# A change to a kernel

A Trainium2 kernel in raw Bass. Each change is traced through the code before it is run; then its result is given, and at the end why.

## The inputs

From the reference program:

~~~python
kernel_name = 'mk_gnn_ffn_d2_gnn_r8_57d61c'
~~~

The reference program's inputs, by name, type and shape:

~~~text
x: float32 [6250, 256]
src: int32 [100000]
dst: int32 [100000]
L0_gnn_W_l: float32 [256, 256]
L0_gnn_b_l: float32 [256]
L0_gnn_W_r: float32 [256, 256]
L0_gnn_b_r: float32 [256]
L0_gnn_att: float32 [4, 64]
L0_gnn_bias: float32 [256]
L0_ffn_sW1: float32 [256, 256]
L0_ffn_sb1: float32 [256]
L0_ffn_sW2: float32 [256, 128]
L0_ffn_sb2: float32 [128]
L0_ffn_sW3: float32 [128, 256]
L0_ffn_sb3: float32 [256]
L0_ffn_eW1: float32 [4, 256, 128]
L0_ffn_eb1: float32 [4, 128]
L0_ffn_eW2: float32 [4, 128, 64]
L0_ffn_eb2: float32 [4, 64]
L0_ffn_eW3: float32 [4, 64, 256]
L0_ffn_eb3: float32 [4, 256]
L0_ffn_gW: float32 [256, 4]
L0_ffn_gb: float32 [4]
L1_gnn_W_proj: float32 [256, 256]
L1_gnn_b_proj: float32 [256]
L1_gnn_W_l: float32 [256, 256]
L1_gnn_b_l: float32 [256]
L1_gnn_W_r: float32 [256, 256]
L1_gnn_gamma: float32 [256]
L1_gnn_beta: float32 [256]
L1_ffn_Wr: float32 [256, 8]
L1_ffn_W1s: float32 [256, 1024]
L1_ffn_b1s: float32 [1024]
L1_ffn_W2s: float32 [1024, 256]
L1_ffn_b2s: float32 [256]
L1_ffn_W1p: float32 [8, 256, 1024]
L1_ffn_b1p: float32 [8, 1024]
L1_ffn_W2p: float32 [8, 1024, 256]
L1_ffn_b2p: float32 [8, 256]
~~~

## The kernel

This version passes the check below. Parts that the changes do not touch are left out, as marked.

~~~python
from contextlib import ExitStack
import numpy as np
import concourse.bass as bass
from concourse import mybir
F32, I32 = mybir.dt.float32, mybir.dt.int32
ALU = mybir.AluOpType
ACT = mybir.ActivationFunctionType
AX = mybir.AxisListType
P = 128
N, E, F = 6250, 100000, 256
KF = F // P
H, C = 4, 64
NT = -(-N // P)
NP = NT * P
TAIL = N - (NT - 1) * P
T = 7
NB = 4
EP = 784
# ... lines 19 to 26 left out
TU = 7
NG = NT // TU
GW = TU * P // 2
assert CH * T == EP and CH % NB == 0 and NG * TU == NT and 0 < ELAST < EP
class Chain:
    def __init__(self, eng, sem):
        self.eng, self.sem, self.n, self.base = eng, sem, 0, 0
# ... lines 34 to 36 left out
    def wait(self):
        if isinstance(self.base, int) and self.base + self.n == 0:
            return
        self.eng.wait_ge(self.sem, self.base + self.n)
    def enter(self, i, per_trip):
        self.before, self.per_trip = self.base + self.n, per_trip
        self.base, self.n = self.before + i * per_trip, 0
    def leave(self, trips):
        assert self.n == self.per_trip, (self.n, self.per_trip)
        self.base, self.n = self.before + trips * self.per_trip, 0
def graph_block_kernel(nc, a, out, stage=9):
    ctx = ExitStack()
    with ctx:
        def dram(name, shape, dt=F32):
            return nc.dram_tensor(name, shape, dt, kind="Internal").ap()
        def sem(name):
            return ctx.enter_context(nc.semaphore(name))
        def sb(name, shape, dt=F32, c=ctx):
            return c.enter_context(nc.sbuf_tensor(name, shape, dt))
        def ps(name, shape, c):
            return c.enter_context(nc.psum_tensor(name, shape, F32))
# ... lines 58 to 64 left out
        X = sb("X", [P, NT, F])
        ident = sb("ident", [P, P])
        ones = sb("ones", [P, P])
# ... lines 68 to 73 left out
        keep, pen = sb("keep", [P, EP]), sb("pen", [P, EP])
        c_v, c_a, c_t, c_p = sem("dve_step"), sem("act_step"), sem("pe_step"), sem("pool_step")
        settle = sem("wait_stood_alone")
        loaded, stored = sem("loaded"), sem("stored")
        total = {"loaded": 0, "stored": 0, "v": 0, "a": 0, "t": 0, "p": 0}
        def load(eng, dst, src):
            eng.dma_start(dst, src).then_inc(loaded, 16)
            total["loaded"] += 16
        def store(eng, dst, src):
            eng.dma_start(dst, src).then_inc(stored, 16)
            total["stored"] += 16
        def chain(eng, s, key):
            c = Chain(eng, s)
            c.n = total[key]
            return c
        def alone(eng):
            eng.sem_inc(settle, 1)
        def prime(eng, *sems):
            for s in sems:
                eng.sem_inc(s, 1)
        def done(eng, s, n):
            eng.wait_ge(s, n + 1)
        def row(vec, n):
            return vec.rearrange("(a n) -> a n", a=1).broadcast_to([P, n])
# ... lines 98 to 100 left out
        with ExitStack() as c:
            node_b = sb("node_b", [P, NT, P], c=c)
            dst_f = sb("dst_f", [P, EP], c=c)
            rows = sb("rows", [P, 2, EP], c=c)
# ... lines 105 to 122 left out
            def _(pool):
# ... lines 124 to 130 left out
                nc.gpsimd.affine_select(out=ident[:, :], in_=ident[:, :], compare_op=ALU.not_equal, fill=1.0,
                                        base=0, pattern=[[-1, P]], channel_multiplier=1).then_inc(s_id, 1)
                nc.gpsimd.iota(node[:, :], [[P, NT]], base=0, channel_multiplier=1,
                               allow_small_or_imprecise_dtypes=True).then_inc(s_id, 1)
# ... lines 135 to 143 left out
            def _(pe):
                pe.wait_ge(s_id, 6)
                pe.wait_ge(s_dst, 2)
                nc.tensor.matmul(dlb[:, :], dl_col[:, 0:1].broadcast_to([P, P]), ident[:, :],
                                 start=True, stop=True).then_inc(c_t, 1)
                total["t"] = 1
            @block.vector
            def _(dve):
# ... lines 152 to 185 left out
                steps = [
# ... lines 187 to 194 left out
                    lambda: nc.vector.tensor_tensor(fb[:, :], fb[:, :], fa[:, :], ALU.mult),
                    lambda: nc.vector.tensor_scalar(fb[:, :], fb[:, :], float(P), None, ALU.add),
                    lambda: nc.vector.tensor_copy(idx_carry[:, :], fb[:, :]),
                ]
                for s in steps:
                    v.wait()
# ... lines 201 to 213 stand in the diff
                xt_ps = [ps(f"xt_ps{b}" + name, [P, 512], c) for b in range(2)]
                mm_ps = [ps(f"mm_ps{b}" + name, [P, 512], c) for b in range(2)]
                xt_ps0 = xt_ps[0]
                ex = ph(c, w, xt_ps0)
                block = c.enter_context(nc.Block())
                def xt_view(b):
                    return xt_ps[b][:, 0:F].rearrange("p (k n) -> p k n", k=KF)
                @block.sync
                def _(sp):
                    ex["loads"](sp)
                    if "rows" in ex:
                        ex["rows"](sp, s_use)
                @block.vector
                def _(dve):
# ... lines 228 to 244 left out
                    nc.vector.scalar_tensor_tensor(out=rstd[:, :], in0=tmp[:, :], scalar=0.25, in1=rstd[:, :],
                                                   op0=ALU.mult, op1=ALU.add).then_inc(s_var, 1)
                    dve.wait_ge(s_std, 1)
                    nc.vector.reciprocal(rstd[:, :], tmp[:, :]).then_inc(s_rstd, 1)
                    dve.wait_ge(s_rstd, 1)
                    with dve.Fori(0, NG) as g:
                        v.enter(g, TU * ex["steps"])
                        for j in range(TU):
                            t, b = g * TU + j, j % 2
                            done(dve, s_tp, t - 1 if j >= 2 else g * TU)
                            nc.vector.tensor_scalar(xn[:, b:b + 1, :], X[:, bass.ds(t, 1), :], mean[:, bass.ds(t, 1)],
                                                    rstd[:, bass.ds(t, 1)], ALU.subtract, ALU.mult).then_inc(s_xn, 1)
# ... lines 257 to 500 left out
            def _(pool):
                nc.gpsimd.affine_select(out=tri[:, :], in_=ones[:, :], compare_op=ALU.is_ge, fill=0.0,
                                        base=0, pattern=[[-1, P]], channel_multiplier=1).then_inc(s_cst, 1)
# ... lines 504 to 546 left out
            def _(act):
                act.wait_ge(s_cst, 3)
                nc.scalar.activation(wrow[:, :, :], mrow[:, :, :], ACT.Exp).then_inc(s_cst, 1)
            @block.sync
            def _(sp):
                sp.wait_ge(s_cst, 8)
                sp.wait_ge(c_v, total["v"])
                store(sp, soft_carry[0:P, :], crow[:, :])
                sp.wait_ge(stored, total["stored"])
        def group_loop(eng, trip):
            with eng.Fori(0, NG // 2) as i:
                trip(i * 2, 0)
                trip(i * 2 + 1, 1)
            assert NG % 2 == 1
            trip(NG - 1, 0)
# ... lines 562 to 567 left out
        with ExitStack() as c:
# ... lines 569 to 576 left out
            def _(sp):
                load(sp, bias[:, :], row(a["L0_gnn_bias"], F))
                def trip(g, b):
                    sp.wait_ge(s_mfree, g + 1)
                    for buf, tab in ((ol, own_l), (orr, own_r)):
                        sp.dma_start(buf[:, b, :, :], tab[:, bass.ds(g * TU, TU), :]).then_inc(s_own[b], 16)
                group_loop(sp, trip)
            @block.gpsimd
            def _(pool):
                def trip(g, b):
# ... lines 587 to 598 left out
            def _(act):
                def trip(g, b):
                    act.wait_ge(s_mexp_in, g + 1)
                    nc.scalar.activation(wexp[:, :, :, :], wexp[:, :, :, :], ACT.Exp).then_inc(s_mexp, 1)
                group_loop(act, trip)
            @block.vector
            def _(dve):
# ... lines 606 to 608 left out
                K = 22
                before = v.n
                def trip(g, b):
                    v.base, v.n = before + g * K, 0
                    fr, num = slice(0, F), lambda x: x[:, b, :, 0:F].rearrange("p t (h c) -> p t h c", h=H)
                    def step(ins):
                        v(ins)
                        v.wait()
# ... lines 617 to 631 left out
                    nc.vector.tensor_tensor(wexp[:, 2], self_l[:, :, :], mtop[:, :, :], ALU.subtract).then_inc(s_mexp_in, 1)
# ... lines 633 to 643 left out
                    xg = X[:, bass.ds(g * TU, TU), :]
                    step(nc.vector.tensor_tensor(xg, xg, bias[:, :].unsqueeze(1).broadcast_to([P, TU, F]), ALU.add))
                    step(nc.vector.tensor_tensor(ge[:, b, :, fr], ge[:, b, :, fr], gc[:, b, :, fr], ALU.add))
                    step(nc.vector.tensor_tensor(ge[:, b, :, fr], ge[:, b, :, fr], ol[:, b, :, fr], ALU.add))
                    step(nc.vector.tensor_tensor(xg, xg, ge[:, b, :, fr], ALU.add))
                    dve.sem_inc(s_mfree, 1)
                    assert v.n == K, v.n
                group_loop(dve, trip)
# ... lines 652 to 664 stand in the diff
                    if bias_in is not None:
                        if j == 0:
                            dve.wait_ge(loaded, total["loaded"])
                        nc.vector.tensor_tensor(gate[:, t, 0:ne], m, gb[:, 0:ne].unsqueeze(1), ALU.add).then_inc(s_use, 1)
                    else:
# ... lines 670 to 676 stand in the diff
                inner = ex["consume"]
                def consume(v, dve, mm, g, j, s_use):
                    s_gate_of[0] = s_use
# ... lines 680 to 686 stand in the diff
            s_z = sem(f"{name}_bias_zeroed")
            nr = ne + 1
            with ExitStack() as c:
                G = lambda n: sb(f"{name}_{n}", [P, NT, ne], c=c)
                pr, eq, s1, s2 = G("pr"), G("eq"), G("s1"), G("s2")
                R = lambda n: sb(f"{name}_{n}", [P, NT], c=c)
                r0, v1, v2, kk = R("r0"), R("v1"), R("v2"), R("kk")
                rank = sb(f"{name}_rank", [P, ne], c=c)
# ... lines 695 to 698 left out
                tp = ps(f"{name}_tp", [P, 512], c)
# ... lines 700 to 702 left out
                def _(pool):
                    nc.gpsimd.memset(bd[:, :, :], 0.0).then_inc(s_z, 1)
                    nc.gpsimd.iota(rank[:, :], [[-1, ne]], base=ne, channel_multiplier=0,
                                   allow_small_or_imprecise_dtypes=True).then_inc(s_z, 1)
# ... lines 707 to 714 left out
                def _(dve):
                    v = chain(dve, c_v, "v")
                    def step(ins):
                        v(ins)
                        v.wait()
                    g = gate[:, :, 0:ne]
                    wide = lambda x: x[:, :].unsqueeze(2).broadcast_to([P, NT, ne])
# ... lines 722 to 740 stand in the diff
                        step(nc.vector.memset(v1[:, :], 1.0))
                    step(nc.vector.tensor_tensor(r0[:, :], v1[:, :], v2[:, :], ALU.add))
                    step(nc.vector.reciprocal(r0[:, :], r0[:, :]))
                    step(nc.vector.tensor_tensor(s1[:, :, :], s1[:, :, :], wide(v1), ALU.mult))
                    step(nc.vector.tensor_tensor(s2[:, :, :], s2[:, :, :], wide(v2), ALU.mult))
                    step(nc.vector.tensor_tensor(s1[:, :, :], s1[:, :, :], s2[:, :, :], ALU.add))
# ... lines 747 to 749 left out
                    before, K = v.n, 2
                    prime(dve, s_bu)
                    def trip(k, b):
# ... lines 753 to 756 left out
                        xg = X[:, bass.ds(k * TU, TU), :]
                        v(nc.vector.tensor_tensor(xg, xg, bp[:, :, :], ALU.add))
                        dve.sem_inc(s_bu, 1)
# ... lines 760 to 762 left out
                def _(act):
                    act.wait_ge(s_ex, 1)
                    nc.scalar.activation(pr[:, :, :], pr[:, :, :], ACT.Exp).then_inc(s_exd, 1)
                    if soft_top:
                        act.wait_ge(s_ex, 2)
                        nc.scalar.activation(v2[:, :], v2[:, :], ACT.Exp).then_inc(s_exd, 1)
                    def trip(k, b):
                        act.wait_ge(s_tp, k + 1)
                        nc.scalar.activation(wts[:, b, :], tp[0:TU * nr, 0:P], ACT.Copy).then_inc(s_wt, 1)
                    group_loop(act, trip)
                @block.tensor
                def _(pe):
                    pe.wait_ge(loaded, total["loaded"])
                    def trip(k, b):
                        pe.wait_ge(c_v, total["v_before_bias"] + k * 2 + 1)
                        alone(pe)
                        nc.tensor.transpose(tp[0:TU * nr, 0:P], stage_w[:, b, :], ident[:, :]).then_inc(s_tp, 1)
# ... lines 780 to 790 left out
        with ExitStack() as c:
            NETS = [(2, P)] + [(1, 64)] * 4
            w1 = [sb(f"f0w1_{n}", [P, KF, ch * P], c=c) for n, (ch, _) in enumerate(NETS)]
            w2 = [sb(f"f0w2_{n}", [P, ch, h2], c=c) for n, (ch, h2) in enumerate(NETS)]
            w3 = [sb(f"f0w3_{n}", [h2, F], c=c) for n, (_, h2) in enumerate(NETS)]
            NB1 = 2 + 4 + 1 + 4
            brow, bcol = sb("f0brow", [NB1, P], c=c), sb("f0bcol", [P, NB1], c=c)
# ... lines 798 to 801 left out
            yp = ps("f0y", [P, TU, F], c)
            block = c.enter_context(nc.Block())
            A = [(n, hf, ch) for n, (chs, _) in enumerate(NETS) for hf in range(2) for ch in range(chs)]
# ... lines 805 to 824 left out
            def _(pool):
                nc.gpsimd.memset(brow[:, :], 0.0).then_inc(s_bt, 1)
# ... lines 827 to 914 left out
            def loads(sp):
                load(sp, wn[:, :, :], a["L1_gnn_W_proj"].rearrange("(o p) i -> p o i", p=P))
                for b in range(2):
                    sp.dma_start(bias[:, b * P:(b + 1) * P], row(a["L1_gnn_b_proj"][b * P:(b + 1) * P], P)).then_inc(s_xst[b], 16)
# ... lines 919 to 1035 left out
            def _(sp):
                sp.wait_ge(s_mc, 5)
                store(sp, max_carry[0:P, :], crow[:, :])
                sp.wait_ge(stored, total["stored"])
# ... lines 1040 to 1045 left out
        with ExitStack() as c:
# ... lines 1047 to 1062 left out
                def trip(g, b):
                    sp.wait_ge(s_fr, g + 1)
                    sp.dma_start(ox[:, b, :, :], own_x[:, bass.ds(g * TU, TU), :]).then_inc(s_ow[b], 16)
# ... lines 1066 to 1127 left out
            def _(act):
# ... lines 1129 to 1133 left out
                def trip(g, b):
                    for j in range(TU):
# ... lines 1136 to 1142 left out
                        for o in range(KF):
                            m = nc.scalar.activation(XT[:, o, bass.ds(t * P, P)], ob[q][:, o * P:(o + 1) * P], ACT.Relu,
                                                     bias=bl[:, o:o + 1])
# ... lines 1146 to 1151 left out
        with ExitStack() as c:
# ... lines 1153 to 1160 left out
            def _(sp):
                with nc.allow_non_contiguous_dma(reason="256 values each"):
                    load(sp, gm[:, :], a["L1_gnn_gamma"].rearrange("(k p) -> p k", p=P))
                    load(sp, bt[:, :], a["L1_gnn_beta"].rearrange("(k p) -> p k", p=P))
# ... lines 1165 to 1191 left out
            def _(dve):
# ... lines 1193 to 1203 left out
                dve.wait_ge(loaded, total["loaded"])
# ... lines 1205 to 1208 left out
                    v.wait()
                nc.vector.tensor_tensor(shf[:, :], bt[:, :], shf[:, :], ALU.subtract).then_inc(s_bp, 1)
                with dve.Fori(0, NG) as g:
                    for j in range(TU):
                        t, q = g * TU + j, j % 2
                        done(dve, s_nt, t + 1)
                        xt = X[:, bass.ds(t, 1), :]
# ... lines 1216 to 1339 stand in the diff
        with nc.Block() as block:
            @block.sync
            def _(sp):
                sp.dma_start(out[0:(NT - 1) * P, :].rearrange("(t p) f -> p t f", p=P), X[:, 0:NT - 1, :]).then_inc(s_out, 16)
                sp.dma_start(out[(NT - 1) * P:N, :], X[0:TAIL, NT - 1, :]).then_inc(s_out, 16)
                sp.wait_ge(s_out, 32)
_INS = ["x", "src", "dst",
# ... lines 1347 to 1367 left out
~~~

## The check

Each version is built for the chip and then run in the instruction-level simulator with its race detector on. The run must end, and the outputs must be finite and agree with the reference within bounds. A version can fail by a data race, a semaphore race, a deadlock, NaN or inf, wrong values, a read of memory that it has not written, or a refusal by the build. The simulator fills memory that was never written with NaN and refuses most reads of bytes that still belong to an earlier tile.

## Change 1, to the kernel above

~~~diff
--- before.py
+++ after.py
@@ -201,13 +201,14 @@
                     v(s())
                 v.wait()
                 total["v"] = v.n
-        def norm_phase(name, width, tokens, ph):
+        def norm_phase(name, width, tokens, ph, keep=None):
             s_var, s_std, s_rstd = sem(f"{name}_var_ready"), sem(f"{name}_std_ready"), sem(f"{name}_rstd_ready")
             s_xn, s_tp, s_ev = sem(f"{name}_xn_ready"), sem(f"{name}_transposed"), sem(f"{name}_xT_ready")
             s_xt, s_mm, s_use = sem(f"{name}_xT_kept"), sem(f"{name}_product"), sem(f"{name}_product_used")
             with ExitStack() as c:
                 st6 = sb("st6" + name, [P, NT, 6], c=c)
-                mean, rstd, tmp = (sb(n + name, [P, NT], c=c) for n in ("mean", "rstd", "tmp"))
+                mean, rstd = keep or (sb(n + name, [P, NT], c=c) for n in ("mean", "rstd"))
+                tmp = sb("tmp" + name, [P, NT], c=c)
                 xn = sb("xn" + name, [P, 2, F], c=c)
                 xts = sb("xts" + name, [P, 2, KF, P], c=c)
                 w = sb("w" + name, [P, KF, width], c=c)
@@ -652,13 +653,30 @@
                 total["v"] = before + NG * K
         XT = sb("XT", [P, KF, NP])
         gate = sb("gate", [P, NT, 8])
-        def gated(name, ne, w_in, bias_in):
+        def top_two(step, pr, eq, sels, vals, r0, kk, rank, ne):
+            wide = lambda x: x[:, :].unsqueeze(2).broadcast_to([P, NT, ne])
+            rk = rank[:, :].unsqueeze(1).broadcast_to([P, NT, ne])
+            step(nc.vector.tensor_reduce(r0[:, :], pr[:, :, :], AX.X, ALU.add))
+            step(nc.vector.reciprocal(r0[:, :], r0[:, :]))
+            step(nc.vector.tensor_tensor(pr[:, :, :], pr[:, :, :], wide(r0), ALU.mult))
+            for val, sel in zip(vals, sels):
+                step(nc.vector.tensor_reduce(val[:, :], pr[:, :, :], AX.X, ALU.max))
+                step(nc.vector.tensor_tensor(eq[:, :, :], pr[:, :, :], wide(val), ALU.is_equal))
+                step(nc.vector.tensor_tensor(eq[:, :, :], eq[:, :, :], rk, ALU.mult))
+                step(nc.vector.tensor_reduce(kk[:, :], eq[:, :, :], AX.X, ALU.max))
+                step(nc.vector.tensor_tensor(sel[:, :, :], rk, wide(kk), ALU.is_equal))
+                step(nc.vector.scalar_tensor_tensor(out=pr[:, :, :], in0=sel[:, :, :], scalar=-2.0, in1=pr[:, :, :],
+                                                    op0=ALU.mult, op1=ALU.add))
+        def gated(name, ne, w_in, bias_in, keep=None, more=None):
             def build(c, w, bank):
                 gb = sb(f"{name}_gb", [P, 8], c=c)
+                pool_more, sp_more = more(c) if more else (None, None)
                 def loads(sp):
                     load(sp, w[:, :, :], w_in.rearrange("(k p) n -> p k n", p=P))
                     if bias_in is not None:
                         load(sp, gb[:, 0:ne], row(bias_in, ne))
+                    if sp_more:
+                        sp_more(sp)
                 def consume(v, dve, mm, g, j, s_use):
                     t = bass.ds(g * TU + j, 1)
                     m = mm[:, 0:ne].unsqueeze(1)
@@ -670,7 +688,10 @@
                         nc.vector.tensor_scalar(gate[:, t, 0:ne], m, 1.0, None, ALU.mult).then_inc(s_use, 1)
                 def last(v, dve):
                     done(dve, s_gate_of[0], NT)
-                return {"loads": loads, "consume": consume, "steps": 0, "last": last}
+                ex = {"loads": loads, "consume": consume, "steps": 0, "last": last}
+                if pool_more:
+                    ex["pool"] = pool_more
+                return ex
             s_gate_of = [None]
             def with_use(c, w, bank):
                 ex = build(c, w, bank)
@@ -680,7 +701,7 @@
                     inner(v, dve, mm, g, j, s_use)
                 ex["consume"] = consume
                 return ex
-            norm_phase(name, ne, XT, with_use)
+            norm_phase(name, ne, XT, with_use, keep)
         def route_phase(name, ne, soft_top, out_bias):
             s_ex, s_exd = sem(f"{name}_exponents_ready"), sem(f"{name}_exp_ready")
             s_tp, s_wt, s_bm, s_bu = (sem(f"{name}_{n}") for n in ("weights_transposed", "weightsT_ready", "bias_product", "bias_used"))
@@ -722,19 +743,8 @@
                     step(nc.vector.tensor_reduce(r0[:, :], g, AX.X, ALU.max))
                     nc.vector.tensor_tensor(pr[:, :, :], g, wide(r0), ALU.subtract).then_inc(s_ex, 1)
                     dve.wait_ge(s_exd, 1)
-                    step(nc.vector.tensor_reduce(r0[:, :], pr[:, :, :], AX.X, ALU.add))
-                    step(nc.vector.reciprocal(r0[:, :], r0[:, :]))
-                    step(nc.vector.tensor_tensor(pr[:, :, :], pr[:, :, :], wide(r0), ALU.mult))
                     dve.wait_ge(s_z, 2)
-                    rk = rank[:, :].unsqueeze(1).broadcast_to([P, NT, ne])
-                    for val, sel in ((v1, s1), (v2, s2)):
-                        step(nc.vector.tensor_reduce(val[:, :], pr[:, :, :], AX.X, ALU.max))
-                        step(nc.vector.tensor_tensor(eq[:, :, :], pr[:, :, :], wide(val), ALU.is_equal))
-                        step(nc.vector.tensor_tensor(eq[:, :, :], eq[:, :, :], rk, ALU.mult))
-                        step(nc.vector.tensor_reduce(kk[:, :], eq[:, :, :], AX.X, ALU.max))
-                        step(nc.vector.tensor_tensor(sel[:, :, :], rk, wide(kk), ALU.is_equal))
-                        step(nc.vector.scalar_tensor_tensor(out=pr[:, :, :], in0=sel[:, :, :], scalar=-2.0, in1=pr[:, :, :],
-                                                            op0=ALU.mult, op1=ALU.add))
+                    top_two(step, pr, eq, (s1, s2), (v1, v2), r0, kk, rank, ne)
                     if soft_top:
                         nc.vector.tensor_tensor(v2[:, :], v2[:, :], v1[:, :], ALU.subtract).then_inc(s_ex, 1)
                         dve.wait_ge(s_exd, 2)
@@ -1216,124 +1226,371 @@
                         nc.vector.tensor_tensor(xt, xt, nb_[q][:, 0:F].unsqueeze(1), ALU.add).then_inc(s_nu, 1)
                 done(dve, s_nu, NT)
                 total["v"] = v.n
-        gated("gate1", 8, a["L1_ffn_Wr"], None)
-        route_phase("route1", 8, False, (a["L1_ffn_b2p"], a["L1_ffn_b2s"]))
         NE, FH = 8, 1024
         NF = FH // P
-        s_wl = [sem("expert_weights_landed0"), sem("expert_weights_landed1")]
-        s_h, s_hr, s_h2, s_y, s_yu, s_be = (sem(n) for n in ("hidden_product", "hidden_ready", "hidden_used", "expert_out_ready",
-                                                             "expert_out_used", "expert_bias_step"))
+        ST = 2 * P
+        MT = -(-(2 * NP + NE * (ST - 1)) // ST)
+        ET = -(-NP // ST)
+        assert MT % 2 == 1 and NP < 2 ** 24
+        slot_x, slot_y = dram("slot_x", (MT * ST, F)), dram("slot_y", (MT * ST, F))
+        bias_tab = dram("bias_tab", (NE, P, NF))
+        pos = [sb(f"slot{k}", [P, NT], I32) for k in range(2)]
+        wsel = [sb(f"weight{k}", [P, NT]) for k in range(2)]
+        tile_e = sb("tile_e", [P, MT], I32)
+        sbcol = sb("sbcol", [P, NF])
+        mean1, rstd1 = sb("mean1", [P, NT]), sb("rstd1", [P, NT])
+        s_zr, s_zf = sem("slot_zeros_ready"), sem("slots_zeroed")
+        def zero_slots(c):
+            zt = sb("slot_zeros", [P, 6, F], c=c)
+            def pool_(pool):
+                nc.gpsimd.memset(zt[:, :, :], 0.0).then_inc(s_zr, 1)
+            def sp_(sp):
+                sp.wait_ge(s_zr, 1)
+                view = slot_x.rearrange("(p q) f -> p q f", p=P)
+                for q in range(0, MT * ST // P, 6):
+                    sp.dma_start(view[:, q:q + 6, :], zt[:, :, :]).then_inc(s_zf, 16)
+            assert MT * ST // P % 6 == 0
+            return pool_, sp_
+        gated("gate1", 8, a["L1_ffn_Wr"], None, keep=(mean1, rstd1), more=zero_slots)
+        s_sh, s_shr, s_sh2, s_sy, s_syu = (sem(n) for n in ("shared_hidden_product", "shared_hidden_ready", "shared_hidden_used",
+                                                            "shared_out_ready", "shared_out_used"))
+        class Shared:
+            def __init__(self, c, tag):
+                self.w1 = sb("shw1" + tag, [P, KF, FH], c=c)
+                self.w2 = sb("shw2" + tag, [P, NF, F], c=c)
+                self.ht = sb("shht" + tag, [P, 2, 2 * GW], c=c)
+                self.hp = [ps(f"shh{b}" + tag, [P, 2, 512], c) for b in range(1)]
+                self.yp = ps("shy" + tag, [P, TU, F], c)
+                self.h_at = lambda f, hf: self.hp[0][:, hf, 0:GW]
+            def loads(self, sp):
+                load(sp, self.w1[:, :, :], a["L1_ffn_W1s"].rearrange("(k p) n -> p k n", p=P))
+                load(sp, self.w2[:, :, :], a["L1_ffn_W2s"].rearrange("(k p) n -> p k n", p=P))
+            def pe(self, pe, g0, g1):
+                with pe.Fori(g0, g1) as g:
+                    for f in range(NF + 1):
+                        if f < NF:
+                            for hf in range(2):
+                                done(pe, s_shr, (g * NF + f) * 2 + hf - 1 if f or hf else g * NF * 2)
+                                for k in range(KF):
+                                    m = nc.tensor.matmul(self.h_at(f, hf), self.w1[:, k, f * P:(f + 1) * P],
+                                                         XT[:, k, bass.ds(g * (2 * GW) + hf * GW, GW)],
+                                                         start=(k == 0), stop=(k == KF - 1))
+                                m.then_inc(s_sh, 1)
+                        if f >= 1:
+                            q = f - 1
+                            done(pe, s_shr, (g * NF + q + 1) * 2)
+                            if q == 0:
+                                done(pe, s_syu, g)
+                            for j in range(TU):
+                                m = nc.tensor.matmul(self.yp[:, j, :], self.ht[:, q % 2, j * P:(j + 1) * P], self.w2[:, q, :],
+                                                     start=(q == 0 and j % 2 == 0),
+                                                     stop=(q == NF - 1 and (j % 2 == 1 or j == TU - 1)))
+                            m.then_inc(s_sh2 if q < NF - 1 else s_sy, 1)
+            def act(self, act, g0, g1):
+                with act.Fori(g0, g1) as g:
+                    for f in range(NF):
+                        for hf in range(2):
+                            done(act, s_sh, (g * NF + f) * 2 + hf + 1)
+                            if f >= 2:
+                                done(act, s_sh2, g * (NF - 1) + f - 1)
+                            elif f == 0:
+                                done(act, s_sh2, g * (NF - 1))
+                            else:
+                                done(act, s_sy, g)
+                            nc.scalar.activation(self.ht[:, f % 2, hf * GW:(hf + 1) * GW], self.h_at(f, hf),
+                                                 ACT.Gelu, bias=sbcol[:, f:f + 1]).then_inc(s_shr, 1)
+            def dve(self, dve, v, g):
+                done(dve, s_sy, g + 1)
+                xg = X[:, g * TU:(g + 1) * TU, :]
+                v.wait()
+                nc.vector.tensor_tensor(xg, xg, self.yp[:, :, :], ALU.add).then_inc(s_syu, 1)
+                done(dve, s_syu, g + 1)
+        G0 = 4
+        s_rt, s_rte = sem("routing_step"), sem("gates_exp_ready")
+        s_nr, s_pi, s_sc = sem("normalized_rows_ready"), sem("slot_index_ready"), [sem("rows_scattered0"), sem("rows_scattered1")]
         with ExitStack() as c:
-            w1 = sb("f1w1", [P, 2, KF, FH], c=c)
-            w2 = sb("f1w2", [P, 2, NF, F], c=c)
+            sh = Shared(c, "a")
             brow, bcol = sb("f1brow", [(NE + 1) * NF, P], c=c), sb("f1bcol", [P, (NE + 1) * NF], c=c)
-            bcur = sb("f1bcur", [P, 2, NF], c=c)
-            ht = sb("f1ht", [P, 2, 2 * GW], c=c)
-            hp = [ps(f"f1h{b}", [P, 2, 512], c) for b in range(2)]
-            yp = ps("f1y", [P, TU, F], c)
+            b2s = sb("f1b2s", [P, F], c=c)
+            low = sb("low", [P, P], c=c)
+            G = lambda n: sb(f"r1_{n}", [P, NT, NE], c=c)
+            pr, eq, s1, s2, sel, tot, rk_ = G("pr"), G("eq"), G("s1"), G("s2"), G("sel"), G("tot"), G("rk")
+            incl = sb("r1_incl", [P, NE, NT], c=c)
+            R = lambda n: sb(f"r1_{n}", [P, NT], c=c)
+            r0, v1, v2, kk, onest = R("r0"), R("v1"), R("v2"), R("kk"), R("ones")
+            rank = sb("r1_rank", [P, NE], c=c)
+            thr, cmp_ = sb("r1_thr", [P, ET], c=c), sb("r1_cmp", [P, NE, ET], c=c)
+            ntl, tend, base = (sb(f"r1_{n}", [P, NE], c=c) for n in ("ntl", "tend", "base"))
+            tno, tcm, tex = sb("r1_tno", [P, MT], c=c), sb("r1_tcm", [P, MT, NE], c=c), sb("r1_tex", [P, MT], c=c)
+            xrow = sb("r1_xrow", [P, 2, TU, F], c=c)
+            pi = sb("r1_pi", [P, 2, 2, TU], I32, c=c)
+            rp = ps("r1_rp", [P, 2, 512], c)
             block = c.enter_context(nc.Block())
-            def experts(eng, one):
-                one(0, 0)
-                with eng.Fori(0, NE // 2) as i:
-                    one(i * 2 + 1, 1)
-                    one(i * 2 + 2, 0)
             @block.sync
             def _(sp):
+                sh.loads(sp)
                 load(sp, brow[0:NF, :], a["L1_ffn_b1s"].rearrange("(c p) -> c p", p=P))
                 load(sp, brow[NF:, :], a["L1_ffn_b1p"].rearrange("e (c p) -> (e c) p", p=P))
-                def weights(e, b):
-                    if isinstance(e, int):
-                        s1, s2 = a["L1_ffn_W1s"], a["L1_ffn_W2s"]
-                    else:
-                        sp.wait_ge(s_y, e * NG)
-                        s1 = a["L1_ffn_W1p"][bass.ds(e - 1, 1)].rearrange("e k n -> (e k) n")
-                        s2 = a["L1_ffn_W2p"][bass.ds(e - 1, 1)].rearrange("e k n -> (e k) n")
-                    sp.dma_start(w1[:, b], s1.rearrange("(k p) n -> p k n", p=P)).then_inc(s_wl[b], 16)
-                    sp.dma_start(w2[:, b], s2.rearrange("(k p) n -> p k n", p=P)).then_inc(s_wl[b], 16)
-                experts(sp, weights)
+                load(sp, b2s[:, :], row(a["L1_ffn_b2s"], F))
+                sp.wait_ge(s_rt, 7)
+                store(sp, bias_tab.rearrange("e p c -> p e c"), bcol[:, NF:].rearrange("p (e c) -> p e c", e=NE))
+                sp.wait_ge(stored, total["stored"])
+            @block.gpsimd
+            def _(pool):
+                for out_, pat, b_ in ((rank[:, :], [[-1, NE]], NE), (thr[:, :], [[ST, ET]], 0), (tno[:, :], [[1, MT]], 0)):
+                    nc.gpsimd.iota(out_, pat, base=b_, channel_multiplier=0, allow_small_or_imprecise_dtypes=True).then_inc(s_rt, 1)
+                nc.gpsimd.affine_select(out=low[:, :], in_=ones[:, :], compare_op=ALU.is_gt, fill=0.0,
+                                        base=0, pattern=[[1, P]], channel_multiplier=-1).then_inc(s_rt, 1)
+                nc.gpsimd.memset(onest[:, :], 1.0).then_inc(s_rt, 1)
+                pool.wait_ge(s_zf, 16 * (MT * ST // P // 6))
+                pool.wait_ge(s_rt, 11)
+                def trip(g, b):
+                    pool.wait_ge(s_nr, g + 1)
+                    alone(pool)
+                    for k in range(2):
+                        nc.gpsimd.tensor_copy(pi[:, b, k, :], pos[k][:, bass.ds(g * TU, TU)]).then_inc(s_pi, 1)
+                    pool.wait_ge(s_pi, 2 * (g + 1))
+                    alone(pool)
+                    for j in range(TU):
+                        for k in range(2):
+                            pool.indirect_dma_start(slot_x, bass.IndirectOffsetOnAxis(pi[:, b, k, j:j + 1], 0),
+                                                    xrow[:, b, j, :], None).then_inc(s_sc[b], 16)
+                group_loop(pool, trip)
+                for b in range(2):
+                    pool.wait_ge(s_sc[b], 32 * TU * ((NG + 1 - b) // 2))
             @block.tensor
             def _(pe):
                 pe.wait_ge(loaded, total["loaded"])
-                pe.sem_inc(s_y, NG)
-                nc.tensor.transpose(hp[0][:, 0, 0:(NE + 1) * NF], brow[:, :], ident[0:(NE + 1) * NF, 0:(NE + 1) * NF]).then_inc(s_be, 1)
-                pe.wait_ge(s_be, 2)
-                prime(pe, s_h, s_h2)
-                def expert(e, b):
-                    pe.wait_ge(s_wl[b], 16 * (e - b + 2))
-                    alone(pe)
-                    with pe.Fori(0, NG) as g:
-                        n = e * NG + g
-                        for f in range(NF + 1):
-                            if f < NF:
-                                done(pe, s_hr, n * NF + f - 1 if f else n * NF)
-                                for hf in range(2):
-                                    for k in range(KF):
-                                        m = nc.tensor.matmul(hp[f % 2][:, hf, 0:GW], w1[:, b, k, f * P:(f + 1) * P],
-                                                             XT[:, k, bass.ds(g * (2 * GW) + hf * GW, GW)],
-                                                             start=(k == 0), stop=(k == KF - 1))
-                                m.then_inc(s_h, 1)
-                            if f >= 1:
-                                q = f - 1
-                                done(pe, s_hr, n * NF + q + 1)
-                                if q == 0:
-                                    done(pe, s_yu, n)
-                                for j in range(TU):
-                                    m = nc.tensor.matmul(yp[:, j, :], ht[:, q % 2, j * P:(j + 1) * P], w2[:, b, q, :],
-                                                         start=(q == 0 and j % 2 == 0),
-                                                         stop=(q == NF - 1 and (j % 2 == 1 or j == TU - 1)))
-                                m.then_inc(s_h2 if q < NF - 1 else s_y, 1)
-                experts(pe, expert)
+                nb1 = (NE + 1) * NF
+                pe.wait_ge(s_rt, 5)
+                nc.tensor.transpose(rp[:, 0, 0:nb1], brow[:, :], ident[0:nb1, 0:nb1]).then_inc(s_rt, 1)
+                prime(pe, s_sh, s_sh2, s_sy)
+                pe.wait_ge(s_rt, 7)
+                sh.pe(pe, 0, 1)
+                pe.wait_ge(s_rt, 9)
+                nc.tensor.matmul(rp[:, 0, 0:NT * NE], low[:, :], sel[:, :, :].rearrange("p t e -> p (t e)"), start=True, stop=True)
+                nc.tensor.matmul(rp[:, 1, 0:NT * NE], ones[:, :], sel[:, :, :].rearrange("p t e -> p (t e)"),
+                                 start=True, stop=True).then_inc(s_rt, 1)
+                sh.pe(pe, 1, G0)
             @block.scalar
             def _(act):
-                act.wait_ge(s_be, 1)
-                nc.scalar.activation(bcol[:, :], hp[0][:, 0, 0:(NE + 1) * NF], ACT.Copy).then_inc(s_be, 1)
-                act.wait_ge(s_be, 2)
-                prime(act, s_hr)
-                def expert(e, b):
-                    if isinstance(e, int):
-                        nc.scalar.activation(bcur[:, b, :], bcol[:, 0:NF], ACT.Copy).then_inc(s_be, 1)
-                    else:
-                        act.wait_ge(s_hr, e * NG * NF + 1)
-                        alone(act)
-                        nc.scalar.activation(bcur[:, b, :], bcol[:, bass.ds(e * NF, NF)], ACT.Copy).then_inc(s_be, 1)
-                    act.wait_ge(s_be, e + 3)
-                    alone(act)
-                    with act.Fori(0, NG) as g:
-                        n = e * NG + g
-                        for f in range(NF):
-                            done(act, s_h, n * NF + f + 1)
-                            if f >= 2:
-                                done(act, s_h2, n * (NF - 1) + f - 1)
-                            elif f == 0:
-                                done(act, s_h2, n * (NF - 1))
-                            else:
-                                act.wait_ge(s_y, NG + n)
-                            nc.scalar.activation(ht[:, f % 2, :].rearrange("p (a n) -> p a n", a=2), hp[f % 2][:, :, 0:GW],
-                                                 ACT.Gelu, bias=bcur[:, b, f:f + 1]).then_inc(s_hr, 1)
-                experts(act, expert)
+                act.wait_ge(s_rt, 6)
+                nc.scalar.activation(sbcol[:, :], rp[:, 0, 0:NF], ACT.Copy).then_inc(s_rte, 1)
+                nc.scalar.activation(bcol[:, :], rp[:, 0, 0:(NE + 1) * NF], ACT.Copy).then_inc(s_rt, 1)
+                prime(act, s_shr)
+                act.wait_ge(s_rt, 8)
+                nc.scalar.activation(pr[:, :, :], pr[:, :, :], ACT.Exp).then_inc(s_rte, 1)
+                sh.act(act, 0, G0)
             @block.vector
             def _(dve):
                 v = chain(dve, c_v, "v")
-                prime(dve, s_yu)
-                before, K = v.n, TU
-                def expert(e, b):
-                    with dve.Fori(0, NG) as g:
-                        n = e * NG + g
-                        v.base, v.n = before + n * K, 0
-                        dve.wait_ge(s_y, NG + n + 1)
+                def step(ins):
+                    v(ins)
+                    v.wait()
+                prime(dve, s_syu)
+                g = gate[:, :, 0:NE]
+                wide = lambda x: x[:, :].unsqueeze(2).broadcast_to([P, NT, NE])
+                step(nc.vector.tensor_reduce(r0[:, :], g, AX.X, ALU.max))
+                dve.wait_ge(s_rt, 7)
+                nc.vector.tensor_tensor(pr[:, :, :], g, wide(r0), ALU.subtract).then_inc(s_rt, 1)
+                dve.wait_ge(s_rte, 2)
+                top_two(step, pr, eq, (s1, s2), (v1, v2), r0, kk, rank, NE)
+                step(nc.vector.tensor_tensor(r0[:, :], v1[:, :], v2[:, :], ALU.add))
+                step(nc.vector.reciprocal(r0[:, :], r0[:, :]))
+                step(nc.vector.tensor_tensor(wsel[0][:, :], v1[:, :], r0[:, :], ALU.mult))
+                step(nc.vector.tensor_tensor(wsel[1][:, :], v2[:, :], r0[:, :], ALU.mult))
+                nc.vector.tensor_tensor(sel[:, :, :], s1[:, :, :], s2[:, :, :], ALU.add).then_inc(s_rt, 1)
+                dve.wait_ge(s_rt, 10)
+                pe_view = lambda k: rp[:, k, 0:NT * NE].rearrange("p (t e) -> p t e", e=NE)
+                step(nc.vector.tensor_copy(tot[:, :, :], pe_view(1)))
+                for e in range(NE):
+                    v(nc.vector.tensor_tensor_scan(incl[:, e, :], onest[:, :], tot[:, :, e], 0.0, ALU.mult, ALU.add))
+                v.wait()
+                step(nc.vector.tensor_tensor(cmp_[:, :, :], incl[:, :, NT - 1:NT].broadcast_to([P, NE, ET]),
+                                             thr[:, :].unsqueeze(1).broadcast_to([P, NE, ET]), ALU.is_gt))
+                step(nc.vector.tensor_reduce(ntl[:, :], cmp_[:, :, :], AX.X, ALU.add))
+                step(nc.vector.tensor_tensor_scan(tend[:, :], onest[:, 0:NE], ntl[:, :], 0.0, ALU.mult, ALU.add))
+                step(nc.vector.tensor_tensor(base[:, :], tend[:, :], ntl[:, :], ALU.subtract))
+                step(nc.vector.tensor_scalar(base[:, :], base[:, :], float(ST), None, ALU.mult))
+                step(nc.vector.tensor_tensor(rk_[:, :, :], pe_view(0), tot[:, :, :], ALU.subtract))
+                step(nc.vector.tensor_tensor(rk_[:, :, :], rk_[:, :, :], incl[:, :, :].rearrange("p e t -> p t e"), ALU.add))
+                step(nc.vector.tensor_tensor(rk_[:, :, :], rk_[:, :, :], base[:, :].unsqueeze(1).broadcast_to([P, NT, NE]), ALU.add))
+                for k, s in enumerate((s1, s2)):
+                    step(nc.vector.tensor_tensor(s[:, :, :], s[:, :, :], rk_[:, :, :], ALU.mult))
+                    step(nc.vector.tensor_reduce(r0[:, :], s[:, :, :], AX.X, ALU.add))
+                    step(nc.vector.tensor_copy(pos[k][:, :], r0[:, :]))
+                step(nc.vector.tensor_tensor(tcm[:, :, :], tend[:, :].unsqueeze(1).broadcast_to([P, MT, NE]),
+                                             tno[:, :].unsqueeze(2).broadcast_to([P, MT, NE]), ALU.is_le))
+                step(nc.vector.tensor_reduce(tex[:, :], tcm[:, :, :], AX.X, ALU.add))
+                step(nc.vector.tensor_scalar(tex[:, :], tex[:, :], float(NE - 1), None, ALU.min))
+                step(nc.vector.tensor_copy(tile_e[:, :], tex[:, :]))
+                dve.sem_inc(s_rt, 1)
+                def rows(g):
+                    b = g % 2
+                    if g >= 2:
+                        dve.wait_ge(s_sc[b], 32 * TU * (g // 2))
+                    xg = X[:, g * TU:(g + 1) * TU, :]
+                    cols = slice(g * TU, (g + 1) * TU)
+                    for j in range(TU):
+                        t = g * TU + j
+                        v(nc.vector.tensor_scalar(xrow[:, b, j, :], X[:, t, :], mean1[:, t:t + 1], rstd1[:, t:t + 1],
+                                                  ALU.subtract, ALU.mult))
+                    v.wait()
+                    dve.sem_inc(s_nr, 1)
+                    step(nc.vector.tensor_tensor(xg, xg, b2s[:, :].unsqueeze(1).broadcast_to([P, TU, F]), ALU.add))
+                dve.wait_ge(loaded, total["loaded"])
+                for g in range(NG):
+                    rows(g)
+                    if g % 2 == 1 or g == NG - 1:
+                        sh.dve(dve, v, g // 2 if g < NG - 1 else G0 - 1)
+                total["v"] = v.n
+        s_wl = [sem("expert_weights_landed0"), sem("expert_weights_landed1")]
+        s_ys = [sem("expert_rows_stored0"), sem("expert_rows_stored1")]
+        s_xtp, s_xts, s_h, s_hr, s_h2, s_y, s_yr = (sem(n) for n in (
+            "slot_x_transposed", "slot_xT_ready", "hidden_product", "hidden_ready", "hidden_used", "expert_out_ready", "expert_rows_ready"))
+        with ExitStack() as c:
+            w1, w2 = sb("ew1", [P, 2, KF, FH], c=c), sb("ew2", [P, 2, NF, F], c=c)
+            b1, b2 = sb("eb1", [P, 2, NF], c=c), sb("eb2", [P, 2, F], c=c)
+            xs, xt = sb("xs", [P, 2, 2, F], c=c), sb("xt", [P, 2, KF, ST], c=c)
+            ht = sb("eht", [P, 2, ST], c=c)
+            yr = sb("yr", [P, 2, 2, F], c=c)
+            hp = [ps(f"eh{b}", [P, 512], c) for b in range(2)]
+            yp = [ps(f"ey{b}", [P, 2, F], c) for b in range(2)]
+            tp = [ps(f"etp{b}", [P, KF, ST], c) for b in range(2)]
+            slots = slot_x.rearrange("(n q p) f -> n p q f", p=P, q=2)
+            slots_y = slot_y.rearrange("(n q p) f -> n p q f", p=P, q=2)
+            block = c.enter_context(nc.Block())
+            PER = 16 * 5
+            def tiles(eng, one):
+                with eng.Fori(0, MT // 2) as i:
+                    one(i * 2, 0)
+                    one(i * 2 + 1, 1)
+                one(MT - 1, 0)
+            @block.sync
+            def _(sp):
+                def one(n, b):
+                    done(sp, s_y, n - 1 if b or isinstance(n, int) else n)
+                    e = sp.value_load(tile_e[0:1, bass.ds(n, 1)], min_val=0, max_val=NE - 1)
+                    for dst, src in ((w1[:, b], a["L1_ffn_W1p"][bass.ds(e, 1)].rearrange("e (k p) n -> p (e k) n", p=P)),
+                                     (w2[:, b], a["L1_ffn_W2p"][bass.ds(e, 1)].rearrange("e (k p) n -> p (e k) n", p=P)),
+                                     (b1[:, b], bias_tab[bass.ds(e, 1)].rearrange("e p c -> (e p) c")),
+                                     (b2[:, b], a["L1_ffn_b2p"][bass.ds(e, 1)].broadcast_to([P, F])),
+                                     (xs[:, b], slots[bass.ds(n, 1)].rearrange("n p q f -> (n p) q f"))):
+                        sp.dma_start(dst, src).then_inc(s_wl[b], 16)
+                tiles(sp, one)
+            @block.tensor
+            def _(pe):
+                prime(pe, s_y, s_h, s_h2, s_xtp)
+                def one(n, b):
+                    pe.wait_ge(s_wl[b], (PER // 2) * (n - b + 2))
+                    for q in range(2):
+                        for k in range(KF):
+                            m = nc.tensor.transpose(tp[b][:, k, q * P:(q + 1) * P], xs[:, b, q, k * P:(k + 1) * P], ident[:, :])
+                    m.then_inc(s_xtp, 1)
+                    done(pe, s_xts, n + 1)
+                    for f in range(NF + 1):
+                        if f < NF:
+                            done(pe, s_hr, n * NF + f - 1 if f else n * NF)
+                            for k in range(KF):
+                                m = nc.tensor.matmul(hp[f % 2][:, 0:ST], w1[:, b, k, f * P:(f + 1) * P], xt[:, b, k, :],
+                                                     start=(k == 0), stop=(k == KF - 1))
+                            m.then_inc(s_h, 1)
+                        if f >= 1:
+                            q = f - 1
+                            done(pe, s_hr, n * NF + q + 1)
+                            if q == 0:
+                                done(pe, s_yr, n - 1 if b or isinstance(n, int) else n)
+                            for j in range(2):
+                                m = nc.tensor.matmul(yp[b][:, j, :], ht[:, q % 2, j * P:(j + 1) * P], w2[:, b, q, :],
+                                                     start=(q == 0 and j == 0), stop=(q == NF - 1 and j == 1))
+                            m.then_inc(s_h2 if q < NF - 1 else s_y, 1)
+                tiles(pe, one)
+            @block.scalar
+            def _(act):
+                prime(act, s_hr)
+                def one(n, b):
+                    act.wait_ge(s_wl[b], (PER // 2) * (n - b + 2))
+                    for f in range(NF):
+                        done(act, s_h, n * NF + f + 1)
+                        if f >= 2:
+                            done(act, s_h2, n * (NF - 1) + f - 1)
+                        elif f == 0:
+                            done(act, s_h2, n * (NF - 1))
+                        else:
+                            done(act, s_y, n)
+                        nc.scalar.activation(ht[:, f % 2, :], hp[f % 2][:, 0:ST], ACT.Gelu,
+                                             bias=b1[:, b, f:f + 1]).then_inc(s_hr, 1)
+                tiles(act, one)
+            @block.vector
+            def _(dve):
+                prime(dve, s_xts, s_yr)
+                def one(n, b):
+                    done(dve, s_xtp, n + 1)
+                    nc.vector.tensor_copy(xt[:, b], tp[b][:, :, :]).then_inc(s_xts, 1)
+                    done(dve, s_y, n + 1)
+                    dve.wait_ge(s_ys[b], 8 * (n - b + 2))
+                    nc.vector.tensor_tensor(yr[:, b], yp[b][:, :, :], b2[:, b].unsqueeze(1).broadcast_to([P, 2, F]),
+                                            ALU.add).then_inc(s_yr, 1)
+                tiles(dve, one)
+            @block.gpsimd
+            def _(pool):
+                for b in range(2):
+                    pool.dma_start(yr[:, b], slots[0]).then_inc(s_ys[b], 16)
+                def one(n, b):
+                    done(pool, s_yr, n + 1)
+                    alone(pool)
+                    pool.dma_start(slots_y[bass.ds(n, 1)].rearrange("n p q f -> (n p) q f"), yr[:, b]).then_inc(s_ys[b], 16)
+                tiles(pool, one)
+                for b in range(2):
+                    pool.wait_ge(s_ys[b], 16 * ((MT + 1 - b) // 2 + 1))
+        s_gi, s_gr, s_gf = sem("sum_index_ready"), [sem("sum_rows_landed0"), sem("sum_rows_landed1")], sem("sum_buffer_free")
+        with ExitStack() as c:
+            sh = Shared(c, "b")
+            rows_ = [sb(f"sum_rows{k}", [P, 2, TU, F], c=c) for k in range(2)]
+            pi = sb("sum_pi", [P, 2, 2, TU], I32, c=c)
+            block = c.enter_context(nc.Block())
+            @block.sync
+            def _(sp):
+                sh.loads(sp)
+            @block.gpsimd
+            def _(pool):
+                def trip(g, b):
+                    pool.wait_ge(s_gf, g + 1)
+                    alone(pool)
+                    for k in range(2):
+                        nc.gpsimd.tensor_copy(pi[:, b, k, :], pos[k][:, bass.ds(g * TU, TU)]).then_inc(s_gi, 1)
+                    pool.wait_ge(s_gi, 2 * (g + 1))
+                    alone(pool)
+                    for j in range(TU):
+                        for k in range(2):
+                            pool.indirect_dma_start(rows_[k][:, b, j, :], None, slot_y,
+                                                    bass.IndirectOffsetOnAxis(pi[:, b, k, j:j + 1], 0)).then_inc(s_gr[b], 16)
+                group_loop(pool, trip)
+            @block.tensor
+            def _(pe):
+                pe.wait_ge(loaded, total["loaded"])
+                sh.pe(pe, G0, NG)
+            @block.scalar
+            def _(act):
+                sh.act(act, G0, NG)
+            @block.vector
+            def _(dve):
+                v = chain(dve, c_v, "v")
+                dve.sem_inc(s_gf, 2)
+                for g in range(NG):
+                    b = g % 2
+                    dve.wait_ge(s_gr[b], 32 * TU * (g // 2 + 1))
+                    for k in range(2):
                         v.wait()
                         for j in range(TU):
-                            xt = X[:, bass.ds(g * TU + j, 1), :]
-                            y = yp[:, j:j + 1, :]
-                            if isinstance(e, int):
-                                v(nc.vector.tensor_tensor(xt, xt, y, ALU.add))
-                            else:
-                                wgt = gate[:, bass.ds(g * TU + j, 1), bass.ds(e - 1, 1)].rearrange("p a b -> p (a b)")
-                                v(nc.vector.scalar_tensor_tensor(out=xt, in0=y, scalar=wgt, in1=xt, op0=ALU.mult, op1=ALU.add))
-                        v.wait()
-                        dve.sem_inc(s_yu, 1)
-                experts(dve, expert)
-                total["v"] = before + (NE + 1) * NG * K
+                            t = g * TU + j
+                            v(nc.vector.scalar_tensor_tensor(out=X[:, t, :], in0=rows_[k][:, b, j, :], scalar=wsel[k][:, t:t + 1],
+                                                             in1=X[:, t, :], op0=ALU.mult, op1=ALU.add))
+                    v.wait()
+                    dve.sem_inc(s_gf, 1)
+                    if g % 2 == 1:
+                        sh.dve(dve, v, G0 + g // 2)
+                total["v"] = v.n
         if stage == 1:
             pass
         s_out = sem("out_stored")
~~~

### Trace

1. Hunks in order:
   - `norm_phase` gains `keep`, so `mean` and `rstd` may come from outside.
   - `top_two` is factored out of the routing code.
   - `gated` gains `keep` and `more`; `more` supplies a pool part and extra sp work.
   - `norm_phase(name, ne, XT, with_use, keep)` passes it on.
   - `route_phase` calls `top_two`.
   - The dense expert loop is replaced. The new parts are DRAM `slot_x`, `slot_y`, `bias_tab`; a zeroing of slots during `gate1`; block 1 (routing, scatter, shared groups 0–3); block 2 (57 expert tiles); and block 3 (gather, shared groups 4–6).

2. Sizes. NT = 49, NP = 6272, NG = 7, GW = 448, ST = 256. MT = ceil((12544 + 2040)/256) = 57, which is odd. ET = 25. `MT * ST // P` = 114 = 19·6, so 19 zeroing DMAs cover `slot_x`, and both asserts hold. Padding to whole tiles needs at most 12544 + 8·255 slots, and 57·256 = 14592 covers that.

3. `top_two` keeps the order of the removed steps. `dve.wait_ge(s_z, 2)` now precedes the reduce, so `rank` is still ready. This closes.

4. Zeroing. `sp_` issues 19 reads of `zt` under `s_zf`, and no printed line of `gate1` waits for `s_zf`. `zt` belongs to the gate's stack. Block 1 allocates `sh.w1` and `sh.w2` (8192 B each) in the freed area, and `sh.loads(sp)` has no `s_zf` wait; only pool waits, with `pool.wait_ge(s_zf, 16 * (MT * ST // P // 6))`. Can those loads overwrite `zt` under a read? Both go out on the SP queue. The Trainium skill's DMA page says that within one queue of one engine, an earlier descriptor has finished reading once a later one completes. That weakens the suspicion without fully closing it. It stays possible. Whether `ex["pool"]` is called is in left-out lines.

5. `s_rt` in block 1. Pool makes five increments, so 5. PE waits 5 and transposes: 6. ACT waits 6, and `bcol` makes 7. DVE waits 7, and `pr` makes 8. ACT waits 8, and its Exp raises `s_rte` to 2. DVE's `sel` makes 9, PE's count matmuls make 10, and DVE's `sem_inc` makes 11, for which pool waits. PE runs `sh.pe(pe, 0, 1)` before waiting for 9. That needs ACT, which goes on after 8, and `done(pe, s_syu, 0)`, which is primed. There is no cycle.

6. PSUM in block 1: `hp` takes 2 banks, `yp` 7168 B (4 banks if rounded), `rp` 2, which makes 8. Whether the raw allocator rounds 3.5 banks up is not shown. The rank arithmetic reads one PSUM input per instruction: `pe_view(1)` is first copied to `tot`, and `rk_` subtracts SBUF `tot` from `pe_view(0)`. That respects the one-PSUM-input limit.

7. `Shared`, with half index i = (g·8+f)·2+hf. PE waits for i−1 uses of the single `hp` pair; that bank half was last used at i−2, so i−1 is the right count. ACT at f=2 waits for `s_sh2` 6·0+1 at g=0, meaning q=0 is done; at f=1 it waits `s_sy` g. DVE calls `sh.dve` for 0, 1, 2, 3 at g = 1, 3, 5, 6, and in block 3 for 4, 5, 6 at g = 1, 3, 5. The counts meet.

8. Scatter. Each group issues 14 DMAs, 224 on `s_sc[b]`, equal to `32 * TU`. At g=2 DVE waits `s_sc[0]` ≥ 224 before rewriting `xrow[:, 0]`. Pool rewrites `pi[:, 0]` only after `s_nr` ≥ 3, which follows that wait. At g=6 the wait is 672, after groups 0, 2 and 4. Pool's closing waits are 896 and 672. The buffers are ordered.

9. Block 2, the loading counts. Each tile makes 5 DMAs, 80 on `s_wl[b]`. PE waits 40·(n−b+2): 80 at n=0 or 1, 160 at n=2 or 3. This is correct provided sp does not run ahead into a buffer still in use. Sp's gate is `done(sp, s_y, n - 1 if b or isinstance(n, int) else n)`.

10. Who reads what sp overwrites? PE reads `w1`, `w2`, `xs`; ACT reads `b1`; DVE reads `b2[:, b]` in `nc.vector.tensor_tensor(yr[:, b], yp[b][:, :, :], b2[:, b]...)`. PE's and ACT's reads for tile m end before `s_y` counts tile m. DVE's read of `b2` starts only after that, at `done(dve, s_y, n + 1)`.

11. Even loop trip, n=2, b=0: sp waits `s_y` ≥ 3, so tiles 0 and 1 are done on PE. Tile 1 on PE needed `done(pe, s_xts, 2)`, DVE's copy for tile 1, which follows DVE's `yr` for tile 0 in DVE's strict FIFO. So `b2[:, 0]` is free. The even trips are closed by the `s_xts` line.

12. Odd trip, n=3, b=1: sp waits `done(sp, s_y, 2)`, also `s_y` ≥ 3. DVE's read of `b2[:, 1]` for tile 1 waits for the same `s_y` ≥ 3 and additionally for `dve.wait_ge(s_ys[b], 8 * (n - b + 2))`, 16. Sp then issues the DMA into `b2[:, 1]`. Does anything make sp wait for `s_yr` of tile 1? Sp's only waits in this block are on `s_y`. PE's finish of tile 1 implies the `xts` copy of tile 1, hence `yr` of tile 0 only. Sp's n=2 step needed the same count. No order exists between DVE's read for tile 1 and sp's write for tile 3.

13. Middle trip n=29: sp waits 28 tiles done; DVE's read for tile 27 is released by that same 28th tile. Last, n=56, b=0, an int: sp waits 55 tiles done, and DVE's read of `b2[:, 0]` for tile 54 is released by the 55th. The same hole recurs on every odd tile from 3 and on the final one. A late store would also delay DVE past the overwrite and add another expert's bias, but the missing order is there whatever the timing.

14. Remaining places. `yr` is guarded: at n=0 or 1 by the dummy DMA's 16, at n=2 or 3 by 32. The final pool waits are 480 and 464, matching 29 and 28 stores plus the dummies. `yp[b]` is guarded for PE by `s_yr`: at n=3 it waits for 2 uses, tile 1 included. In block 3, `s_gf` starts at 2, trips 0 and 1 pass, and trip 2 needs 3 after DVE's group 0; `s_gr[b]` reaches 224 per group. These close.

15. Weighing. The unordered pair on `b2` in block 2 is present on every schedule: sp's DMA write for tile n against VectorE's read for tile n−2, with both released by the same `s_y` value. The `zt` reuse is an earlier but less certain race of the same kind. The bank-rounding question is open and rests on unseen behaviour. The forecast is that the race detector reports a data race.

Verdict before the run: it fails with a data race (chance of passing: 7 in 100).

### Result

The version failed with a data race.

~~~text
RaceCondition: Single-core race (core 0)
WRITE(eb2) without proper synchronization with prior op READ(eb2) which is DVE instruction #7797, but this WRITE is only synchronized with DVE instructions through #7796. The current op is SDMA packets on HWDGE queue of SP (qSPDynamicHW) engines 0,1,2,3,4,5,6,7,8,9,10,11,12,13,14,15 (#500 on engine 0).
Prior Instruction I-9133 : DVE TensorTensor wait:S[expert_rows_stored1]>=R[DVE_tmp_9123] out=[dt.float32@yr_set+512:[[1024, 128], [1, 512]]] in=[dt.float32@ey1_set:[[512, 128], [1, 512]], dt.float32@eb2_set+256:[[512, 128], [0, 2], [1, 256]]] op=AluOpType.add  update:S[expert_rows_ready]++1
Current Instruction I-8683 :  SP DMACopy out=[dt.float32@eb2_set+256:[[512, 128], [1, 256]], R64[SP_bcreg0_lo:SP_bcreg0_hi]] in=[dt.float32@in_L1_ffn_b2p_set:R[SP_tmp_8681][[0, 128], [1, 256]], R64[SP_bcreg0_lo:SP_bcreg0_hi]] queue=qSPDynamicHW mode=Copy oob_is_err=True cce_op=AluOpType.bypass single_packet=False ant_dge_precooked=True  update:S[expert_weights_landed1]+=16
~~~

## Trying a fix

Steps 12 and 13 found this fault. `eb2_set+256` is `b2[:, 1]`, read by I-9133, DVE #7797, which raises `expert_rows_ready`. I-8683, SP's write, is ordered only through #7796. SP must also count `s_yr`; its one gate covers odd, even and last tiles.

~~~diff
--- before.py
+++ after.py
@@ -1471,4 +1471,5 @@
                 def one(n, b):
                     done(sp, s_y, n - 1 if b or isinstance(n, int) else n)
+                    done(sp, s_yr, n - 1 if b or isinstance(n, int) else n)
                     e = sp.value_load(tile_e[0:1, bass.ds(n, 1)], min_val=0, max_val=NE - 1)
                     for dst, src in ((w1[:, b], a["L1_ffn_W1p"][bass.ds(e, 1)].rearrange("e (k p) n -> p (e k) n", p=P)),
~~~

At n=3 SP now needs `s_yr` at 3: the prime and tiles 0 and 1, so the read of `b2[:, 1]` is over; at n=56 it needs 56, which covers tile 54. No cycle arises: the awaited sums use only earlier loads, and VectorE primes the first count. No space or increment changes. The remaining risk is a later fault in block 3 or in values, which this race hid. Chance of passing: 80 in 100.

The patched version passed the check.

The passing run confirms the missing order on `b2`. The patched version was not run on a chip. The added line cures the fault with more order than needed: on even trips it waits for tile n−1's add, where tile n−2's would do, and so gives up that overlap between loads and the add. From n=2 on, the kept `s_y` wait is implied by it. Every part of the change stays, and no other printed place shows this slip.

## Why change 1 failed

A count of finished products frees the buffers that the products read, not one that VectorE reads after them. The rule lies in the code: `s_y` counts PE's work, `s_yr` the completed adds.

Before the change the gate `sp.wait_ge(s_y, e * NG)` was enough, because the SP loads that it released filled `w1` and `w2`, which PE alone read.

A chip could be harmed: the Trainium skill's architecture page states that engines run in parallel unless a semaphore orders them, so a VectorE delayed on `s_ys` could add the new tile's bias (not run).

The trace in hindsight. Steps 10, 12 and 13 decided it, and they hold: they name the reader, the shared count and the missing `s_yr` wait.

Step 7 writes "`s_sh2` 6·0+1". The code has `g * (NF - 1) + f - 1` with NF = 8, so 7·0+1, the same value at g=0.

The other counts recompute: `s_rt` 11, `s_sc` 224, 672 and 896, `s_ys` 480 and 464.

Steps 4 and 6 rested on left-out lines or allocator behaviour. The patched version keeps both the `zt` reuse and the PSUM layout and passes, so the check objects to neither. The `zt` reuse rests on a later write following an earlier read within one ring, and these 128-partition transfers on SP's queue split over the engines alike.

To carry over. When a double-buffered load is released by a producer's semaphore, list every engine that reads the buffer; a reader whose completion that count does not imply needs its own completion ordered before the reload, by its own count or through another wait.
